# A change to a kernel

A Trainium2 kernel in Tile. Each change is traced through the code before it is run; then its result is given, and at the end why.

## The kernel

This version passes the check below.

~~~python
from contextlib import ExitStack
import concourse.bass as bass
import concourse.tile as tile
from concourse import mybir
from concourse.masks import make_identity
from concourse._compat import with_exitstack
F32 = mybir.dt.float32
AF = mybir.ActivationFunctionType
ALU = mybir.AluOpType
P = 128
LEAKY = 0.2
LN_EPS = 1e-5
L0_EPS = 1e-14
FILL = -3.0e38
LOWEST = -3.4e38
L2_NEG = 9.0e15
@with_exitstack
def tile_gnn_stack(
    ctx: ExitStack,
    tc: tile.TileContext,
    x,
    adj,
    l0_a,
    l1_wp,
    l1_bp,
    l1_a_src,
    l1_a_dst,
    l1_gat_g,
    l1_gat_b,
    l1_eps,
    l1_w1,
    l1_b1,
    l1_mlp_g,
    l1_mlp_b,
    l1_w2,
    l1_b2,
    l2_w,
    l2_e,
    l2_bias,
    l3_w,
    l3_a_src,
    l3_a_dst,
    out,
):
    nc = tc.nc
    B, N, D = x.shape
    NB = N // P
    ME = l2_e.shape[1]
    NK = ME // P
    PSUM = bass.MemoryType.PSUM
    cst = ctx.enter_context(tc.tile_pool(name="cst", bufs=1))
    pre = ctx.enter_context(tc.tile_pool(name="pre", bufs=1))
    big = ctx.enter_context(tc.tile_pool(name="big", bufs=5))
    wk = ctx.enter_context(tc.tile_pool(name="wk", bufs=2))
    sm = ctx.enter_context(tc.tile_pool(name="sm", bufs=3))
    ps = ctx.enter_context(tc.tile_pool(name="ps", bufs=2, space=PSUM))
    def const(shape, name):
        return cst.tile(shape, F32, tag=name, name=name)
    def bank(tag, bufs=2):
        return ps.tile([P, 512], F32, tag=tag, name=f"ps_{tag}", bufs=bufs)
    def blk(c):
        return slice(c * P, (c + 1) * P)
    def blocks(t):
        return t.rearrange("p (c d) -> p c d", c=NB)
    def chunk(tag):
        return big.tile([P, N], F32, tag=tag, name=tag)
    adj_n = [chunk("e1") for c in range(NB)]
    for c in range(NB):
        (nc.sync, nc.scalar)[c % 2].dma_start(adj_n[c], adj[blk(c), :])
    def load_x(b):
        t = wk.tile([P, NB, D], F32, tag="x0", name="x0", bufs=3)
        nc.sync.dma_start(t, x[b].rearrange("(c p) d -> p c d", p=P))
        return t
    def column(src, name):
        t = const([P, 1], name)
        nc.gpsimd.dma_start(t, src)
        return t
    def as_column(v):
        return v.rearrange("(p o) -> p o", o=1)
    def row_bc(v, name):
        t = const([P, D], name)
        nc.gpsimd.dma_start(t, v.partition_broadcast(P))
        return t
    def matrix(src, name):
        t = const([P, D], name)
        nc.sync.dma_start(t, src)
        return t
    a_i = column(l0_a[0:P, :], "a_i")
    a_j = column(l0_a[P : 2 * P, :], "a_j")
    ident = const([P, P], "ident")
    make_identity(nc, ident)
    ones = const([P, P], "ones")
    nc.gpsimd.memset(ones, 1.0)
    nhalf = const([P, NB], "nhalf")
    nc.gpsimd.memset(nhalf, -0.5)
    phalf = const([P, 1], "phalf")
    nc.gpsimd.memset(phalf, 0.5)
    def replicated(col, name):
        t = const([P, P], name)
        nc.vector.tensor_scalar(t, ones, col, None, ALU.mult)
        return t
    a_i_rep = replicated(a_i, "a_i_rep")
    a_j_rep = replicated(a_j, "a_j_rep")
    adj_t = const([P, NB, N], "adj_t")
    for j in range(NB):
        pt = bank("tr")
        for c in range(NB):
            nc.tensor.transpose(pt[:, blk(c)], adj_n[c][:, blk(j)], ident)
        nc.vector.tensor_copy(adj_t[:, j, :], pt)
    C = {}
    def prepare_l1():
        wp = matrix(l1_wp, "wp")
        w1 = matrix(l1_w1, "w1")
        w2 = matrix(l1_w2, "w2")
        bp_col = column(as_column(l1_bp), "bp_col")
        asrc = column(as_column(l1_a_src), "l1_asrc")
        adst = column(as_column(l1_a_dst), "l1_adst")
        eps = column(l1_eps.partition_broadcast(P), "l1_eps")
        C["mlp_g"] = column(as_column(l1_mlp_g), "mlp_g")
        C["mlp_b"] = column(as_column(l1_mlp_b), "mlp_b")
        for k, v in (("bp", l1_bp), ("gat_g", l1_gat_g), ("gat_b", l1_gat_b), ("b1", l1_b1), ("b2", l1_b2)):
            C[k] = row_bc(v, k + "_bc")
        C["wp"], C["w1"], C["w2"] = wp, w1, w2
        vecs = score_vectors(wp, asrc, adst, "l1")
        C["l1_ws"], C["l1_wd_rep"] = vecs
        both = const([P, 1], "l1_both")
        nc.vector.tensor_tensor(both, asrc, adst, ALU.add)
        bp_rep = replicated(bp_col, "bp_rep")
        pc = bank("sm", 1)
        nc.tensor.matmul(pc[:, 0:1], bp_rep, both, start=True, stop=True)
        C["l1_sbias"] = const([P, 1], "l1_sbias")
        nc.vector.tensor_copy(C["l1_sbias"], pc[:, 0:1])
        eps1 = const([P, 1], "eps1")
        nc.vector.tensor_scalar(eps1, eps, 1.0, None, ALU.add)
        a1t = const([P, NB, N], "a1t")
        nc.gpsimd.tensor_copy(a1t, adj_t)
        for c in range(NB):
            nc.vector.scalar_tensor_tensor(
                a1t[:, c, blk(c)], ident, eps1, adj_t[:, c, blk(c)], ALU.mult, ALU.add
            )
        C["a1t"] = a1t
        mask1 = const([P, NB, N], "mask1")
        for c in range(NB):
            nc.vector.tensor_scalar(mask1[:, c, :], adj_n[c], 0.0, FILL, ALU.is_le, ALU.mult)
        C["mask1"] = mask1
    def score_vectors(w, asrc, adst, name):
        pt = bank("tr")
        nc.tensor.transpose(pt[:, 0:P], w, ident)
        wt = const([P, P], name + "_wt")
        nc.vector.tensor_copy(wt, pt[:, 0:P])
        pv = bank("sm", 1)
        nc.tensor.matmul(pv[:, 0:1], wt, asrc, start=True, stop=True)
        nc.tensor.matmul(pv[:, 1:2], wt, adst, start=True, stop=True)
        v = const([P, 2], name + "_wsd")
        nc.vector.tensor_copy(v, pv[:, 0:2])
        return v[:, 0:1], replicated(v[:, 1:2], name + "_wd_rep")
    def prepare_l3():
        w3 = matrix(l3_w, "w3")
        asrc = column(l3_a_src, "l3_asrc")
        adst = column(l3_a_dst, "l3_adst")
        C["w3"] = w3
        C["l3_ws"], C["l3_wd_rep"] = score_vectors(w3, asrc, adst, "l3")
        mask3 = const([P, NB, N], "mask3")
        nc.gpsimd.tensor_copy(mask3, C["mask1"])
        for c in range(NB):
            own = pre.tile([P, P], F32, tag="own", name="own")
            nc.vector.tensor_tensor(own, adj_n[c][:, blk(c)], ident, ALU.add)
            nc.vector.tensor_scalar(mask3[:, c, blk(c)], own, 0.0, FILL, ALU.is_le, ALU.mult)
        C["mask3"] = mask3
    def prepare_l2():
        C["w2_0"] = matrix(l2_w[0], "l2_w0")
        C["w2_1"] = matrix(l2_w[1], "l2_w1")
        C["l2_bias"] = row_bc(l2_bias, "l2_bias_bc")
        e_cols = const([P, NK], "e_cols")
        nc.gpsimd.dma_start(e_cols, l2_e.rearrange("o (c p) -> p (o c)", p=P))
        e_last = const([P, 1], "e_last")
        nc.gpsimd.dma_start(e_last, l2_e[0, ME - 1 : ME].partition_broadcast(P))
        kiota = const([P, ME], "kiota")
        nc.gpsimd.iota(kiota, [[1, ME]], 0, 0, allow_small_or_imprecise_dtypes=True)
        kcol = const([P, NK], "kcol")
        nc.gpsimd.iota(kcol, [[P, NK]], 1, 1, allow_small_or_imprecise_dtypes=True)
        before = const([P, P], "before")
        nc.gpsimd.affine_select(
            out=before, in_=ones, compare_op=ALU.is_gt, fill=0.0, base=0,
            pattern=[[1, P]], channel_multiplier=-1,
        )
        m = [chunk("nm3") for c in range(NB)]
        q = [chunk("e3") for c in range(NB)]
        for c in range(NB):
            nc.vector.tensor_scalar(m[c], adj_n[c], 0.0, None, ALU.is_gt)
            nc.vector.tensor_tensor_scan(q[c], m[c], m[c], 0.0, ALU.add, ALU.max)
        yield
        po = bank("sm", 1)
        for c in range(NB):
            nc.tensor.matmul(po[:, c : c + 1], before, q[c][:, N - 1 : N], start=True, stop=c == 0)
            for d in range(c):
                nc.tensor.matmul(po[:, c : c + 1], ones, q[d][:, N - 1 : N], start=False, stop=d == c - 1)
        off = const([P, NB], "off")
        nc.vector.tensor_copy(off, po[:, 0:NB])
        end = const([P, NB], "end")
        for c in range(NB):
            nc.vector.tensor_tensor(end[:, c : c + 1], off[:, c : c + 1], q[c][:, N - 1 : N], ALU.add)
        rows = [pre.tile([P, ME], F32, tag=f"rows{c}", name=f"rows{c}") for c in range(NB)]
        for c in range(NB):
            upto = pre.tile([P, ME], F32, tag="upto", name="upto")
            nc.vector.tensor_scalar(upto, kiota, end[:, c : c + 1], None, ALU.is_lt)
            nc.vector.scalar_tensor_tensor(rows[c], kiota, off[:, c : c + 1], upto, ALU.is_ge, ALU.mult)
        rows_t = []
        for kc in range(NK):
            pt = bank("tr")
            for c in range(NB):
                nc.tensor.transpose(pt[:, blk(c)], rows[c][:, blk(kc)], ident)
            t = chunk("nm1")
            nc.vector.tensor_copy(t, pt)
            rows_t.append(t)
        yield
        for c in range(NB):
            nc.vector.tensor_scalar(q[c], q[c], off[:, c : c + 1], float(2 * ME), ALU.add, ALU.min)
            nc.vector.tensor_tensor(q[c], q[c], m[c], ALU.mult)
        cols = []
        for kc in range(NK):
            pq = bank("mm")
            for c in range(NB):
                nc.tensor.matmul(pq, rows[c][:, blk(kc)], q[c], start=c == 0, stop=c == NB - 1)
            t = chunk("nm1")
            nc.vector.tensor_scalar(t, pq, kcol[:, kc : kc + 1], e_cols[:, kc : kc + 1], ALU.is_equal, ALU.mult)
            cols.append(t)
        yield
        diag = const([P, NB, P], "l2_diag")
        zs = const([P, NB], "l2_z")
        mx = const([P, NB], "l2_mx")
        for c in range(NB):
            pv = bank("mm")
            for kc in range(NK):
                nc.tensor.matmul(pv, rows_t[kc][:, blk(c)], cols[kc], start=kc == 0, stop=kc == NK - 1)
            nc.vector.tensor_scalar(q[c], q[c], ME + 0.5, e_last, ALU.is_gt, ALU.mult)
            nc.vector.tensor_tensor(q[c], pv, q[c], ALU.add)
            nc.vector.tensor_scalar(m[c], m[c], 1.0, L2_NEG, ALU.subtract, ALU.mult)
            nc.vector.tensor_tensor_reduce(
                q[c], q[c], m[c], 1.0, LOWEST, ALU.add, ALU.max, mx[:, c : c + 1]
            )
        nmx = const([P, NB], "l2_nmx")
        nc.vector.tensor_scalar(nmx, mx, -1.0, None, ALU.mult)
        for c in range(NB):
            nc.scalar.activation(q[c], q[c], AF.Exp, bias=nmx[:, c : c + 1], accum_out=zs[:, c : c + 1])
        rz = const([P, NB], "l2_rz")
        nc.vector.reciprocal(rz, zs)
        for c in range(NB):
            nc.vector.tensor_scalar(q[c], q[c], rz[:, c : c + 1], None, ALU.mult)
            nc.vector.tensor_tensor(diag[:, c, :], q[c][:, blk(c)], ident, ALU.mult)
            nc.vector.tensor_tensor(q[c][:, blk(c)], q[c][:, blk(c)], diag[:, c, :], ALU.subtract)
        yield
        rest_t = const([P, NB, N], "l2_rest_t")
        for j in range(NB):
            pt = bank("tr")
            for c in range(NB):
                nc.tensor.transpose(pt[:, blk(c)], q[c][:, blk(j)], ident)
            nc.scalar.copy(rest_t[:, j, :], pt)
        C["l2_diag"], C["l2_rest_t"] = diag, rest_t
    def moments(y, name):
        st = sm.tile([P, NB, 6], F32, tag="st" + name, name="st" + name)
        mv = sm.tile([P, NB, 2], F32, tag="mv" + name, name="mv" + name)
        for c in range(NB):
            nc.vector.bn_stats(st[:, c, :], y[:, c, :])
        for c in range(NB):
            nc.vector.bn_aggr(mv[:, c, :], st[:, c, :])
        return mv
    def rsqrt(v, name):
        r = sm.tile([P, NB], F32, tag="rs" + name, name="rs" + name)
        nc.gpsimd.tensor_tensor(r, v, nhalf, ALU.pow)
        return r
    def rstd_of(mv, name):
        ve = sm.tile([P, NB], F32, tag="ve" + name, name="ve" + name)
        nc.gpsimd.tensor_scalar(ve, mv[:, :, 1], LN_EPS, None, ALU.add)
        return rsqrt(ve, name)
    def normalise(dst, y, mv, r):
        for c in range(NB):
            nc.vector.tensor_scalar(
                dst[:, c, :], y[:, c, :], mv[:, c, 0:1], r[:, c : c + 1], ALU.subtract, ALU.mult
            )
    def layer_norm(dst, y, name):
        mv = moments(y, name)
        normalise(dst, y, mv, rstd_of(mv, name))
    def transposed(xb, name, engine):
        pt = bank("tr")
        for c in range(NB):
            nc.tensor.transpose(pt[:, blk(c)], xb[:, c, :], ident)
        t = wk.tile([P, N], F32, tag="xt", name="xt" + name, bufs=3)
        engine(t, pt)
        return t
    def node_scalars(xt, col):
        pn = bank("sm", 1)
        for c in range(NB):
            nc.tensor.matmul(pn[:, c : c + 1], xt[:, blk(c)], col, start=True, stop=True)
        return pn[:, 0:NB]
    def add_bc(dst, t, row, engine, op=ALU.add):
        engine.tensor_tensor(dst, t, row.unsqueeze(1).to_broadcast([P, NB, D]), op)
    def masked_softmax(xt, s, wd_rep, mask, name):
        pd = bank("bc", 3)
        nc.tensor.matmul(pd, wd_rep, xt, start=True, stop=True)
        slope = features("t1", 3)
        nc.scalar.mul(slope, pd, LEAKY)
        e = []
        mx = sm.tile([P, NB], F32, tag="mx" + name, name="mx" + name)
        nmx = sm.tile([P, NB], F32, tag="nmx" + name, name="nmx" + name)
        z = sm.tile([P, NB], F32, tag="z" + name, name="z" + name)
        for c in range(NB):
            g = big.tile([P, N], F32, tag="g", name="g", bufs=3)
            nc.gpsimd.tensor_tensor(g, slope, mask[:, c, :], ALU.add)
            t = chunk("e" + name)
            e.append(t)
            nc.scalar.activation(t, pd, AF.Relu, bias=s[:, c : c + 1], scale=1.0 - LEAKY)
            nc.vector.tensor_tensor_reduce(t, t, g, 1.0, LOWEST, ALU.add, ALU.max, mx[:, c : c + 1])
        nc.vector.tensor_scalar(nmx, mx, -1.0, None, ALU.mult)
        for c in range(NB):
            nc.scalar.activation(e[c], e[c], AF.Exp, bias=nmx[:, c : c + 1], accum_out=z[:, c : c + 1])
        return e, z
    def node_tile(tag, bufs=2):
        return wk.tile([P, NB, D], F32, tag=tag, name=tag, bufs=bufs)
    def features(tag, bufs=2):
        return wk.tile([P, N], F32, tag=tag, name=tag, bufs=bufs)
    X = {}
    def layer0(b):
        xb = X.pop((0, b))
        xt = transposed(xb, "0", nc.scalar.copy)
        p_s = bank("bc", 3)
        nc.tensor.matmul(p_s, a_i_rep, xt, start=True, stop=True)
        p_t = bank("bc", 3)
        nc.tensor.matmul(p_t, a_j_rep, xt, start=True, stop=True)
        pn = node_scalars(xt, a_j)
        st = sm.tile([P, 2, 6], F32, tag="st0e", name="st0e")
        mv = sm.tile([P, 2, 2], F32, tag="mv0e", name="mv0e")
        for k, p in enumerate((p_s, p_t)):
            nc.vector.bn_stats(st[:, k, :], p)
            nc.vector.bn_aggr(mv[:, k, :], st[:, k, :])
        tot = sm.tile([P, 2], F32, tag="tot0", name="tot0")
        nc.vector.tensor_tensor(tot, mv[:, 0, :], mv[:, 1, :], ALU.add)
        var = sm.tile([P, 1], F32, tag="var0", name="var0")
        nc.gpsimd.tensor_scalar(var, tot[:, 1:2], L0_EPS, None, ALU.add)
        r = sm.tile([P, 1], F32, tag="r0", name="r0")
        nc.gpsimd.tensor_tensor(r, var, nhalf[:, 0:1], ALU.pow)
        sd = sm.tile([P, 1], F32, tag="sd0", name="sd0")
        nc.gpsimd.tensor_tensor(sd, var, phalf, ALU.pow)
        tb = sm.tile([P, NB], F32, tag="tb0", name="tb0")
        nc.vector.tensor_scalar(tb, pn, tot[:, 0:1], sd, ALU.subtract, ALU.add)
        yield
        z = sm.tile([P, NB], F32, tag="z0", name="z0")
        e = []
        for j in range(NB):
            t = chunk("e0")
            e.append(t)
            nc.vector.scalar_tensor_tensor(t, p_s, tb[:, j : j + 1], adj_t[:, j, :], ALU.add, ALU.mult)
            nc.vector.scalar_tensor_tensor(t, t, LEAKY, t, ALU.mult, ALU.max)
            nc.scalar.activation(t, t, AF.Exp, scale=r, accum_out=z[:, j : j + 1])
        yield
        rz = sm.tile([P, NB], F32, tag="rz0", name="rz0")
        nc.vector.reciprocal(rz, z)
        xs = node_tile("xs0")
        for j in range(NB):
            nc.vector.tensor_scalar(xs[:, j, :], xb[:, j, :], rz[:, j : j + 1], None, ALU.mult)
        po = bank("mm")
        for c in range(NB):
            for j in range(NB):
                nc.tensor.matmul(po[:, blk(c)], e[j][:, blk(c)], xs[:, j, :], start=j == 0, stop=j == NB - 1)
        yield
        y = node_tile("y", 3)
        nc.scalar.activation(y, blocks(po), AF.Tanh, scale=0.5)
        nc.gpsimd.tensor_scalar(y, y, 0.5, 0.5, ALU.mult, ALU.add)
        nc.gpsimd.tensor_tensor(y, y, xb, ALU.add)
        x1 = node_tile("x1")
        layer_norm(x1, y, "0")
        X[1, b] = x1
        yield
    def layer1(b):
        xb = X.pop((1, b))
        xt = transposed(xb, "1", nc.scalar.copy)
        ph = bank("mm")
        for c in range(NB):
            nc.tensor.matmul(ph[:, blk(c)], xt[:, blk(c)], C["wp"], start=True, stop=True)
        h = node_tile("h1")
        add_bc(h, blocks(ph), C["bp"], nc.vector)
        s = sm.tile([P, NB], F32, tag="s1", name="s1")
        nc.vector.tensor_scalar(s, node_scalars(xt, C["l1_ws"]), C["l1_sbias"], 1.0 - LEAKY, ALU.add, ALU.mult)
        yield
        e, z = masked_softmax(xt, s, C["l1_wd_rep"], C["mask1"], "1")
        yield
        nm = []
        for j in range(NB):
            pt = bank("tr")
            for c in range(NB):
                nc.tensor.transpose(pt[:, blk(c)], e[c][:, blk(j)], ident)
            t = chunk("nm1")
            nc.vector.tensor_tensor(t, pt, adj_t[:, j, :], ALU.mult)
            nm.append(t)
        yield
        po = bank("mm")
        for c in range(NB):
            for j in range(NB):
                nc.tensor.matmul(po[:, blk(c)], nm[j][:, blk(c)], h[:, j, :], start=j == 0, stop=j == NB - 1)
        o = blocks(po)
        mv = moments(o, "1g")
        ve = sm.tile([P, NB], F32, tag="ve1g", name="ve1g")
        nc.vector.tensor_tensor(ve, z, z, ALU.mult)
        nc.vector.scalar_tensor_tensor(ve, ve, LN_EPS, mv[:, :, 1], ALU.mult, ALU.add)
        hg = node_tile("hg1")
        normalise(hg, o, mv, rsqrt(ve, "1g"))
        add_bc(hg, hg, C["gat_g"], nc.gpsimd, ALU.mult)
        add_bc(hg, hg, C["gat_b"], nc.gpsimd)
        nc.vector.tensor_scalar(hg, hg, 0.0, None, ALU.max)
        hb = node_tile("hb1")
        add_bc(hb, hg, C["b2"], nc.gpsimd)
        yield
        pg = bank("mm")
        for j in range(NB):
            nc.tensor.matmul(pg, hg[:, j, :], C["a1t"][:, j, :], start=j == 0, stop=j == NB - 1)
        gt = features("t1", 3)
        nc.scalar.copy(gt, pg)
        pz = bank("mm")
        for c in range(NB):
            nc.tensor.matmul(pz[:, blk(c)], gt[:, blk(c)], C["w1"], start=True, stop=True)
        zz = node_tile("zz1")
        add_bc(zz, blocks(pz), C["b1"], nc.vector)
        layer_norm(zz, zz, "1z")
        yield
        pt = bank("tr")
        for c in range(NB):
            nc.tensor.transpose(pt[:, blk(c)], zz[:, c, :], ident)
        zt = features("t1", 3)
        nc.scalar.activation(zt, pt, AF.Relu, bias=C["mlp_b"], scale=C["mlp_g"])
        px = bank("mm")
        for c in range(NB):
            nc.tensor.matmul(px[:, blk(c)], zt[:, blk(c)], C["w2"], start=True, stop=True)
        y = node_tile("y", 3)
        nc.vector.tensor_tensor(y, blocks(px), hb, ALU.add)
        nc.vector.scalar_tensor_tensor(y, y, 0.0, xb, ALU.max, ALU.add)
        x2 = node_tile("x2")
        layer_norm(x2, y, "1")
        X[2, b] = x2
        yield
    def layer2(b):
        xb = X.pop((2, b))
        py = bank("mm")
        for j in range(NB):
            nc.tensor.matmul(py, xb[:, j, :], C["l2_rest_t"][:, j, :], start=j == 0, stop=j == NB - 1)
        rt = features("t2", 3)
        nc.scalar.copy(rt, py)
        pd = bank("mm")
        for c in range(NB):
            nc.tensor.matmul(pd[:, blk(c)], xb[:, c, :], C["l2_diag"][:, c, :], start=True, stop=True)
        dt = features("t2", 3)
        nc.scalar.copy(dt, pd)
        xbias = node_tile("xbias2")
        add_bc(xbias, xb, C["l2_bias"], nc.gpsimd)
        yield
        po = bank("mm")
        for c in range(NB):
            nc.tensor.matmul(po[:, blk(c)], rt[:, blk(c)], C["w2_1"], start=True, stop=False)
            nc.tensor.matmul(po[:, blk(c)], dt[:, blk(c)], C["w2_0"], start=False, stop=True)
        y = node_tile("y", 3)
        nc.vector.tensor_tensor(y, blocks(po), xbias, ALU.add)
        x3 = node_tile("x3")
        layer_norm(x3, y, "2")
        X[3, b] = x3
        yield
    def layer3(b):
        xb = X.pop((3, b))
        xt = transposed(xb, "3", nc.scalar.copy)
        s = sm.tile([P, NB], F32, tag="s3", name="s3")
        nc.vector.tensor_scalar(s, node_scalars(xt, C["l3_ws"]), 1.0 - LEAKY, None, ALU.mult)
        yield
        e, z = masked_softmax(xt, s, C["l3_wd_rep"], C["mask3"], "3")
        yield
        nm = []
        for j in range(NB):
            pt = bank("tr")
            for c in range(NB):
                nc.tensor.transpose(pt[:, blk(c)], e[c][:, blk(j)], ident)
            t = chunk("nm3")
            nc.scalar.copy(t, pt)
            nm.append(t)
        yield
        py = bank("mm")
        for j in range(NB):
            nc.tensor.matmul(py, xb[:, j, :], nm[j], start=j == 0, stop=j == NB - 1)
        yt = features("t1", 3)
        nc.scalar.copy(yt, py)
        po = bank("mm")
        for c in range(NB):
            nc.tensor.matmul(po[:, blk(c)], yt[:, blk(c)], C["w3"], start=True, stop=True)
        rz = sm.tile([P, NB], F32, tag="rz3", name="rz3")
        nc.vector.reciprocal(rz, z)
        o = node_tile("o3")
        for c in range(NB):
            nc.vector.tensor_scalar(o[:, c, :], po[:, blk(c)], rz[:, c : c + 1], None, ALU.mult)
        yield
        ex = node_tile("y", 3)
        nc.vector.tensor_scalar(ex, o, 0.0, None, ALU.min)
        nc.scalar.activation(ex, ex, AF.Exp)
        y = node_tile("y", 3)
        nc.vector.scalar_tensor_tensor(y, o, 0.0, ex, ALU.max, ALU.add)
        nc.vector.scalar_tensor_tensor(y, y, -1.0, xb, ALU.add, ALU.add)
        x4 = node_tile("x4")
        layer_norm(x4, y, "3")
        nc.sync.dma_start(out[b].rearrange("(c p) d -> p c d", p=P), x4)
        yield
    def prepare():
        prepare_l1()
        yield
        yield from prepare_l2()
        prepare_l3()
        yield
    AHEAD = 2
    for b in range(min(AHEAD, B)):
        X[0, b] = load_x(b)
    layers = (layer0, layer1, layer2, layer3)
    for step in range(B + len(layers) - 1):
        if step + AHEAD < B:
            X[0, step + AHEAD] = load_x(step + AHEAD)
        running = [f(step - n) for n, f in reversed(list(enumerate(layers))) if 0 <= step - n < B]
        if step == 0:
            running.append(prepare())
        while running:
            for g in list(running):
                if next(g, g) is g:
                    running.remove(g)
_INS = [
    "x", "adj", "L0_gnn_a", "L1_gnn_Wp", "L1_gnn_bp", "L1_gnn_a_src", "L1_gnn_a_dst", "L1_gnn_gat_g",
    "L1_gnn_gat_b", "L1_gnn_eps", "L1_gnn_W1", "L1_gnn_b1", "L1_gnn_mlp_g", "L1_gnn_mlp_b", "L1_gnn_W2",
    "L1_gnn_b2", "L2_gnn_W", "L2_gnn_e", "L2_gnn_bias", "L3_gnn_W", "L3_gnn_a_src", "L3_gnn_a_dst",
]
def kernel(**inputs):
    import numpy as np
    import concourse.bacc as bacc
    from concourse.bass_utils import run_bass_kernel_spmd
    nc = bacc.Bacc("TRN2", target_bir_lowering=False, num_devices=1)
    arrays, args = {}, []
    for name in _INS:
        a = np.ascontiguousarray(inputs[name])
        arrays[f"in_{name}"] = a
        args.append(nc.dram_tensor(f"in_{name}", a.shape, mybir.dt.from_np(a.dtype), kind="ExternalInput").ap())
    shape = inputs["x"].shape
    args.append(nc.dram_tensor("out", shape, F32, kind="ExternalOutput").ap())
    with tile.TileContext(nc) as tc:
        tile_gnn_stack(tc, *args)
    r = run_bass_kernel_spmd(nc, [arrays], core_ids=[0])
    return r.results[0]["out"]
~~~

## The check

Each version is built for the chip and then run in the instruction-level simulator with its race detector on. The run must end, and the outputs must be finite and agree with the reference within bounds. A version can fail by a data race, a semaphore race, a deadlock, NaN or inf, wrong values, a read of memory that it has not written, or a refusal by the build. The simulator fills memory that was never written with NaN and refuses most reads of bytes that still belong to an earlier tile. Tile gives a tile its slot at its first write; tiles of one tag take their slots in the order in which the code first writes them, while other ready work may be reordered; a deadlock over slots is found when the kernel is built. The race detector takes semaphore waits and drains, with what follows from them, as order. Queue order serves between TensorE's matmuls and transposes, except in the row-tile case below; on another engine it does not order a compute instruction's write after an earlier compute instruction's read, whatever the distance. It also counts as data races, when nothing orders them, two engines on one PSUM bank and 32-partition quadrant, reads included; two matmuls from different row tiles of one tiling mode into one bank and quadrant; and two Pool instructions in which different Q7 cores both read or both write the same 16 partitions, the cores being counted from each operand's start partition. A wait on an engine's compute instruction covers its earlier compute instructions. Most reads of SBUF or PSUM bytes last written under another tensor's name are refused, padding included.

## Change 1, to the kernel above

~~~diff
--- before.py
+++ after.py
@@ -14,6 +14,7 @@
 FILL = -3.0e38
 LOWEST = -3.4e38
 L2_NEG = 9.0e15
+STAGE = "stage"
 @with_exitstack
 def tile_gnn_stack(
     ctx: ExitStack,
@@ -49,8 +50,7 @@
     NK = ME // P
     PSUM = bass.MemoryType.PSUM
     cst = ctx.enter_context(tc.tile_pool(name="cst", bufs=1))
-    pre = ctx.enter_context(tc.tile_pool(name="pre", bufs=1))
-    big = ctx.enter_context(tc.tile_pool(name="big", bufs=5))
+    big = ctx.enter_context(tc.tile_pool(name="big", bufs=1))
     wk = ctx.enter_context(tc.tile_pool(name="wk", bufs=2))
     sm = ctx.enter_context(tc.tile_pool(name="sm", bufs=3))
     ps = ctx.enter_context(tc.tile_pool(name="ps", bufs=2, space=PSUM))
@@ -62,8 +62,9 @@
         return slice(c * P, (c + 1) * P)
     def blocks(t):
         return t.rearrange("p (c d) -> p c d", c=NB)
+    CHUNKS = {"e0": 6, "e1": 8, "e3": 8, "nm": 6, "g": 3}
     def chunk(tag):
-        return big.tile([P, N], F32, tag=tag, name=tag)
+        return big.tile([P, N], F32, tag=tag, name=tag, bufs=CHUNKS[tag])
     adj_n = [chunk("e1") for c in range(NB)]
     for c in range(NB):
         (nc.sync, nc.scalar)[c % 2].dma_start(adj_n[c], adj[blk(c), :])
@@ -163,7 +164,7 @@
         mask3 = const([P, NB, N], "mask3")
         nc.gpsimd.tensor_copy(mask3, C["mask1"])
         for c in range(NB):
-            own = pre.tile([P, P], F32, tag="own", name="own")
+            own = chunk("g")[:, 0:P]
             nc.vector.tensor_tensor(own, adj_n[c][:, blk(c)], ident, ALU.add)
             nc.vector.tensor_scalar(mask3[:, c, blk(c)], own, 0.0, FILL, ALU.is_le, ALU.mult)
         C["mask3"] = mask3
@@ -184,7 +185,7 @@
             out=before, in_=ones, compare_op=ALU.is_gt, fill=0.0, base=0,
             pattern=[[1, P]], channel_multiplier=-1,
         )
-        m = [chunk("nm3") for c in range(NB)]
+        m = [chunk("nm") for c in range(NB)]
         q = [chunk("e3") for c in range(NB)]
         for c in range(NB):
             nc.vector.tensor_scalar(m[c], adj_n[c], 0.0, None, ALU.is_gt)
@@ -200,9 +201,9 @@
         end = const([P, NB], "end")
         for c in range(NB):
             nc.vector.tensor_tensor(end[:, c : c + 1], off[:, c : c + 1], q[c][:, N - 1 : N], ALU.add)
-        rows = [pre.tile([P, ME], F32, tag=f"rows{c}", name=f"rows{c}") for c in range(NB)]
-        for c in range(NB):
-            upto = pre.tile([P, ME], F32, tag="upto", name="upto")
+        rows = [chunk("e3")[:, 0:ME] for c in range(NB)]
+        for c in range(NB):
+            upto = chunk("g")[:, 0:ME]
             nc.vector.tensor_scalar(upto, kiota, end[:, c : c + 1], None, ALU.is_lt)
             nc.vector.scalar_tensor_tensor(rows[c], kiota, off[:, c : c + 1], upto, ALU.is_ge, ALU.mult)
         rows_t = []
@@ -210,7 +211,7 @@
             pt = bank("tr")
             for c in range(NB):
                 nc.tensor.transpose(pt[:, blk(c)], rows[c][:, blk(kc)], ident)
-            t = chunk("nm1")
+            t = features("t2", 3)
             nc.vector.tensor_copy(t, pt)
             rows_t.append(t)
         yield
@@ -222,7 +223,7 @@
             pq = bank("mm")
             for c in range(NB):
                 nc.tensor.matmul(pq, rows[c][:, blk(kc)], q[c], start=c == 0, stop=c == NB - 1)
-            t = chunk("nm1")
+            t = chunk("nm")
             nc.vector.tensor_scalar(t, pq, kcol[:, kc : kc + 1], e_cols[:, kc : kc + 1], ALU.is_equal, ALU.mult)
             cols.append(t)
         yield
@@ -305,7 +306,7 @@
         nmx = sm.tile([P, NB], F32, tag="nmx" + name, name="nmx" + name)
         z = sm.tile([P, NB], F32, tag="z" + name, name="z" + name)
         for c in range(NB):
-            g = big.tile([P, N], F32, tag="g", name="g", bufs=3)
+            g = chunk("g")
             nc.gpsimd.tensor_tensor(g, slope, mask[:, c, :], ALU.add)
             t = chunk("e" + name)
             e.append(t)
@@ -319,9 +320,7 @@
         return wk.tile([P, NB, D], F32, tag=tag, name=tag, bufs=bufs)
     def features(tag, bufs=2):
         return wk.tile([P, N], F32, tag=tag, name=tag, bufs=bufs)
-    X = {}
-    def layer0(b):
-        xb = X.pop((0, b))
+    def layer0(xb):
         xt = transposed(xb, "0", nc.scalar.copy)
         p_s = bank("bc", 3)
         nc.tensor.matmul(p_s, a_i_rep, xt, start=True, stop=True)
@@ -367,12 +366,10 @@
         nc.scalar.activation(y, blocks(po), AF.Tanh, scale=0.5)
         nc.gpsimd.tensor_scalar(y, y, 0.5, 0.5, ALU.mult, ALU.add)
         nc.gpsimd.tensor_tensor(y, y, xb, ALU.add)
-        x1 = node_tile("x1")
+        x1 = node_tile("x1", 4)
         layer_norm(x1, y, "0")
-        X[1, b] = x1
-        yield
-    def layer1(b):
-        xb = X.pop((1, b))
+        return x1
+    def layer1(xb):
         xt = transposed(xb, "1", nc.scalar.copy)
         ph = bank("mm")
         for c in range(NB):
@@ -383,13 +380,13 @@
         nc.vector.tensor_scalar(s, node_scalars(xt, C["l1_ws"]), C["l1_sbias"], 1.0 - LEAKY, ALU.add, ALU.mult)
         yield
         e, z = masked_softmax(xt, s, C["l1_wd_rep"], C["mask1"], "1")
-        yield
+        yield STAGE
         nm = []
         for j in range(NB):
             pt = bank("tr")
             for c in range(NB):
                 nc.tensor.transpose(pt[:, blk(c)], e[c][:, blk(j)], ident)
-            t = chunk("nm1")
+            t = chunk("nm")
             nc.vector.tensor_tensor(t, pt, adj_t[:, j, :], ALU.mult)
             nm.append(t)
         yield
@@ -409,7 +406,7 @@
         nc.vector.tensor_scalar(hg, hg, 0.0, None, ALU.max)
         hb = node_tile("hb1")
         add_bc(hb, hg, C["b2"], nc.gpsimd)
-        yield
+        yield STAGE
         pg = bank("mm")
         for j in range(NB):
             nc.tensor.matmul(pg, hg[:, j, :], C["a1t"][:, j, :], start=j == 0, stop=j == NB - 1)
@@ -435,10 +432,8 @@
         nc.vector.scalar_tensor_tensor(y, y, 0.0, xb, ALU.max, ALU.add)
         x2 = node_tile("x2")
         layer_norm(x2, y, "1")
-        X[2, b] = x2
-        yield
-    def layer2(b):
-        xb = X.pop((2, b))
+        return x2
+    def layer2(xb):
         py = bank("mm")
         for j in range(NB):
             nc.tensor.matmul(py, xb[:, j, :], C["l2_rest_t"][:, j, :], start=j == 0, stop=j == NB - 1)
@@ -458,24 +453,22 @@
             nc.tensor.matmul(po[:, blk(c)], dt[:, blk(c)], C["w2_0"], start=False, stop=True)
         y = node_tile("y", 3)
         nc.vector.tensor_tensor(y, blocks(po), xbias, ALU.add)
-        x3 = node_tile("x3")
+        x3 = node_tile("x3", 3)
         layer_norm(x3, y, "2")
-        X[3, b] = x3
-        yield
-    def layer3(b):
-        xb = X.pop((3, b))
+        return x3
+    def layer3(xb, b):
         xt = transposed(xb, "3", nc.scalar.copy)
         s = sm.tile([P, NB], F32, tag="s3", name="s3")
         nc.vector.tensor_scalar(s, node_scalars(xt, C["l3_ws"]), 1.0 - LEAKY, None, ALU.mult)
         yield
         e, z = masked_softmax(xt, s, C["l3_wd_rep"], C["mask3"], "3")
-        yield
+        yield STAGE
         nm = []
         for j in range(NB):
             pt = bank("tr")
             for c in range(NB):
                 nc.tensor.transpose(pt[:, blk(c)], e[c][:, blk(j)], ident)
-            t = chunk("nm3")
+            t = chunk("nm")
             nc.scalar.copy(t, pt)
             nm.append(t)
         yield
@@ -503,26 +496,39 @@
         layer_norm(x4, y, "3")
         nc.sync.dma_start(out[b].rearrange("(c p) d -> p c d", p=P), x4)
         yield
+    X = {}
     def prepare():
         prepare_l1()
-        yield
+        yield STAGE
         yield from prepare_l2()
         prepare_l3()
-        yield
-    AHEAD = 2
-    for b in range(min(AHEAD, B)):
-        X[0, b] = load_x(b)
-    layers = (layer0, layer1, layer2, layer3)
-    for step in range(B + len(layers) - 1):
-        if step + AHEAD < B:
-            X[0, step + AHEAD] = load_x(step + AHEAD)
-        running = [f(step - n) for n, f in reversed(list(enumerate(layers))) if 0 <= step - n < B]
-        if step == 0:
-            running.append(prepare())
+    def network(b):
+        x1 = yield from layer0(X.pop(b))
+        yield STAGE
+        x2 = yield from layer1(x1)
+        yield STAGE
+        x3 = yield from layer2(x2)
+        yield STAGE
+        yield from layer3(x3, b)
+    ahead = 2
+    for b in range(min(ahead, B)):
+        X[b] = load_x(b)
+    live = [prepare()]
+    b = 0
+    while live or b < B:
+        if b + ahead < B:
+            X[b + ahead] = load_x(b + ahead)
+        if b < B:
+            live.append(network(b))
+        b += 1
+        running = list(live)
         while running:
             for g in list(running):
-                if next(g, g) is g:
+                said = next(g, "end")
+                if said is not None:
                     running.remove(g)
+                if said == "end":
+                    live.remove(g)
 _INS = [
     "x", "adj", "L0_gnn_a", "L1_gnn_Wp", "L1_gnn_bp", "L1_gnn_a_src", "L1_gnn_a_dst", "L1_gnn_gat_g",
     "L1_gnn_gat_b", "L1_gnn_eps", "L1_gnn_W1", "L1_gnn_b1", "L1_gnn_mlp_g", "L1_gnn_mlp_b", "L1_gnn_W2",
~~~

### Trace

**1. The diff, hunk by hunk.**
- `STAGE` is a new string constant.
- Pool `pre` goes. Pool `big` gets `bufs=1`, with per-tag counts from `CHUNKS`: e0 6, e1 8, e3 8, nm 6, g 3.
- `own`, `upto` and `rows` become slices of `g` and `e3` chunks.
- `m`, `cols` and both layers' `nm` share tag `nm`. `rows_t` moves to `t2`.
- `x1` gets 4 buffers and `x3` gets 3.
- Layers become sub-generators of `network(b)`, cut at `yield STAGE`. The driver resumes each live generator until it says `STAGE` or `"end"`.

**2. Shapes.** `bank` is [P, 512] and `pt[:, blk(c)]` fills it, so NB is at most 4; the figures below take N=512, NB=4, D=128. In the passing code NK `rows_t` and NK `cols` were live together in 5 slots of `nm1`, so NK is at most 2 and ME at most 256. Slices `[:, 0:ME]` and `[:, 0:P]` therefore stay inside a [P, 512] chunk. B is not printed.

**3. Driver.** Does the loop end, and does each name exist before it is read?
- `next(g, "end")` returns None on a plain yield, so the generator stays in `running`. `STAGE` takes it out of `running` only; `"end"` also takes it out of `live`.
- Step 0: `prepare_l1` runs first, then `layer0(0)`.
- Step 1: all of `prepare_l2` and `prepare_l3`, beside `layer1(0)` up to softmax and `layer0(1)`.
- `C["mask1"]` is set in step 0. `C["l2_rest_t"]` and `C["mask3"]` are set in step 1 and read from steps 4 and 5. This closes.

**4. Timetable of network b.** Step b: layer0 in 4 rounds. Step b+1: layer1 to softmax (L1A). Step b+2: `nm` to `hb` (L1B). Step b+3: the rest of layer1 (L1C). Step b+4: layer2. Step b+5: layer3 to softmax (L3A). Step b+6: the rest (L3B). Older networks come first in each round.

**5. Activations held over steps.**
- `x1(s)` is written in step s and last read in step s+3; 4 slots cover s-3 to s.
- `x2` is written in b+3 and read in round 1 of b+4; 2 suffice.
- `x3` is written in b+4 and last read in b+6; 3 suffice.
- `h(s-1)` is written in round 1 while `h(s-2)` waits for round 2; 2 suffice.
- `hb(s-3)` is read in round 2 before `hb(s-2)` is written, and 2 slots would hold both anyway.
- `z1` and `z3` cross one step with 3 slots. All close.

**6. Tags `e1`, `e3`, `g`, `t2`.** `adj_n` takes four e1 slots until `prepare_l3` in step 1; `e1(0)` takes the other four. `e1(1)`, in step 2, follows the last `adj_n` read. Four `q` and four `rows` fill e3's eight slots, all finished in step 1; `e3(0)` comes in step 5. `g` tiles are used up at once by their own trip. `t2` holds at most two `rows_t` until the end of `prepare_l2`; layer2 first uses it in step 4. Each read range was written under its own tile.

**7. Tag `nm` during preparation.** Four `m` plus two `cols` make exactly 6, all in step 1. The first layer1 `nm` is in step 2. It closes with no slack.

**8. Tag `nm` in the steady state.** Do L3B and L1B meet in one step? L3B of network s-6 and L1B of network s-2 are both in step s. At s=6 these are networks 0 and 4, which needs B of at least 5. Round 1 of step 6, in code order:
- Network 0 (L3B): four `pt`, four `nm` written by `nc.scalar.copy(t, pt)`, then `yield`. Their readers, `nc.tensor.matmul(py, xb[:, j, :], nm[j], ...)`, come in round 2.
- Network 1 (L3A): one `tr` bank. Network 2 (layer2): `mm` banks `py`, `pd`. Network 3 (L1C): `mm` banks `pg`, `pz`.
- Network 4 (L1B): four `pt`, four `nm` by `nc.vector.tensor_tensor(t, pt, adj_t[:, j, :], ALU.mult)`, then `yield`.
- Network 5 (L1A), if B is at least 6: one `tr` bank in `transposed`, then `mm` bank `ph`.
- Network 6 (layer0), if present: one `tr` bank.

Eight `nm` tiles are wanted with six slots. Network 4 gets two; its third needs a slot of network 0, freed only by network 0's `py` matmuls.

**9. Can those matmuls be moved forward?** Other ready work may be reordered, so this must be followed. `py` of network 0 is an `mm` tile, with 2 banks, and its first write comes after those of round 1 in that tag. With network 5 present, the tile before it is `ph` of network 5, reading `xt`, which needs a `tr` bank. Tag `tr` has 2 banks. Network 4's third and fourth `pt` precede network 5's: the third stays occupied until the blocked third `nm` is written, the fourth until the fourth `nm`. So network 5's transpose gets no bank, `ph` is not first written, and `py` of network 0 may not overtake it.

The cycle: third `nm` of network 4 → `py` of network 0 → `ph` of network 5 → `xt` of network 5 → a `tr` bank → the third `nm` (or the fourth, behind it in the tag). Engine assignment does not break it, because every link is a slot, the order of a tag or a data dependency.

**10. With B exactly 5.** There is no network 5, so `py` of network 0 can get its bank after `pz` of network 3 and the wait resolves. With B of 4 or less the two parts never meet. The cycle therefore needs B of at least 6. A seven-step pipeline with `x1` at four buffers suits a longer batch, but no printed line fixes B.

**11. Other shared tags.** `xt` has three users per step and 3 slots. `bc` holds `p_s` and `p_t` over one round, and its third bank serves the two softmaxes in turn. `y` and `t1` tiles are used up within their segment. The `sm` bank is read before each `yield`. These close.

**12. Space.** In bytes with ME=256: large constants 55,296; `big` 31 × 2,048 = 63,488; `wk` 40 × 2,048 = 81,920; `sm` about 5,300; small columns about 1,100. That is about 207,100, against the about 208 KiB that the Trainium skill's SBUF page gives as usable, so it fits. PSUM tags are unchanged at 2+2+3+1 = 8 banks.

**13. Weighing.** New slices, moved tiles, generator order and space all close. Tag `nm` does not: six slots serve two producers that each write four tiles before either reads, and `tr` and `mm` order closes a cycle once six networks exist. The build would find it before any run. The remaining doubt is the unprinted B. The forecast is a slot deadlock.

Verdict before the run: it deadlocks (chance of passing: 17 in 100).

### Result

The version deadlocked.

~~~text
DeadlockException: Deadlock detected!
Tile nm_1975 (needed by I-1976, InstTensorTensor from kernel.py::390) is waiting for a slot of tag 'nm' (without tag= or offset=, a tile's tag is its name) of pool 'big' (bufs=6); all of that tag's slots are held by nm_1871, nm_1878, nm_1885, nm_1892, nm_1961, nm_1968.
Tile x0_2316 (needed by I-2317, InstDMACopy from kernel.py::73) is waiting for a slot of tag 'x0' (without tag= or offset=, a tile's tag is its name) of pool 'wk' (bufs=3); all of that tag's slots are held by x0_1152, x0_1485, x0_1864.
Tile ps_tr_1984 (needed by I-1985, InstMatmult from kernel.py::288) is waiting for a slot of tag 'tr' of pool 'ps' (bufs=2); all of that tag's slots are held by ps_tr_1970, ps_tr_1977.
If the tiles on a line above must be live at the same time, raise bufs= for their tag or give some of them another tag.
  line 549, in kernel: with tile.TileContext(nc) as tc:
~~~

## Trying a fix

Steps 8 and 9 found this: nm_1871 to nm_1892 are network 0's, nm_1961 and nm_1968 network 4's, nm_1975 its refused third. ps_tr_1970 and ps_tr_1977 are its third and fourth `pt`; ps_tr_1984 is network 5's transpose. x0_2316 is a later load stuck behind the cycle.

~~~diff
--- before.py
+++ after.py
@@ -472,5 +472,4 @@
             nc.scalar.copy(t, pt)
             nm.append(t)
-        yield
         py = bank("mm")
         for j in range(NB):
~~~

Without that `yield`, network 0's `py` precedes network 4's `nm` and network 5's `ph` in code, so its `mm` bank no longer waits on them. In code order `nm` then holds four tiles at most in the steady state and six in preparation. `mm`, `x3`, `t1` and `y` stay within their counts, and no space is added. The remaining risk is a fault that the deadlock hid, such as the tight SBUF total or a race. Chance of passing: 88 in 100.

The patched version passed the check.

The run confirms that taking out one `yield` removes the deadlock and that nothing hidden behind it fails the check; the patched version was not run on a chip. It cures the fault and keeps the change's six `nm` slots and cuts. It gives up the round between `layer3`'s `nm` and `py`. `"nm": 8` would also give each producer four slots; no run tested it.

## Why change 1 failed

Tile gives a tile its slot at first write, in code order within a tag, so a tile must not need a slot whose remaining reader itself waits for that tile, through data, slots or the order of another tag. The check's text states the slot rule. Before the change `nm1` and `nm3` were separate tags of five slots, so the two layers' four tiles never competed.

On a chip. The build stops while the instructions are being ordered, so no program exists and nothing reaches a chip.

The trace in hindsight. The forecast was right, and by the real cause. Steps 8 and 9 decided it. The patched version moves the `py` segment and the rest of `layer3` after it one round forward and passes, which agrees with step 8's point that network 0's slots wait on `py`. It does not test the `ph` link of step 9 alone; the message names neither `ph` nor `py`. That only `py` reads network 0's `nm` tiles, and that `ph` comes just before it in tag `mm`, follows from the code.

One small false number is in step 12, "small columns about 1,100": 26 small constants padded to 32 bytes make 832, so the total is about 206,800 and still fits. Step 11 is loose on `bc`: `p_t` is last read by `bn_stats` before the first `yield`, so only `p_s` is held into the next round; the tag closes all the same.

Step 10's doubt, that no printed line fixes B, is largely settled: a tile after `x0_1864`, likely network 8's load, was requested, so B is likely at least 10.

To carry over. When a pipeline is cut into more steps and two stages' tags are merged, list which stages meet in one step and add up the tiles each writes before its own readers run. Compare that sum with the tag's slots, and follow the order of the other shared tags to see whether the reader can still be reached.
